# A change to a kernel

A Trainium2 kernel in Tile for eight cores. Each change is traced through the code before it is run; then its result is given, and at the end why.

## The reference

~~~python
import numpy as np
import jax
import jax.numpy as jnp
def _softmax(x, axis=-1):
    return jax.nn.softmax(x, axis=axis)
def _gelu(x):
    return jax.nn.gelu(x, approximate=True)
def _silu(x):
    return jax.nn.silu(x)
def _sigmoid(x):
    return jax.nn.sigmoid(x)
def _layernorm(x, axis=-1, eps=1e-05):
    m = jnp.mean(x, axis=axis, keepdims=True)
    v = jnp.var(x, axis=axis, keepdims=True)
    return (x - m) / jnp.sqrt(v + eps)
def _scatter_add(tgt, idx, src, axis=0):
    return tgt.at[idx].add(src)
def _segment_sum(src, seg, n):
    return jax.ops.segment_sum(src, seg, n)
kernel_name = 'mk_rec_standalone_d1_rec_r8_7e6605'
def setup_float32(seed: int=0):
    np.random.seed(seed)
    _w = jnp.asarray
    def _rec_inputs():
        import jax
        import jax.numpy as jnp
        _rk = jax.random.key(0)
        r_emb_inputs = 7.22013e-05 + 1.00017 * jax.random.normal(jax.random.fold_in(_rk, 1), (2048, 16, 256), jnp.float32)
        return r_emb_inputs
    r_emb_inputs = _rec_inputs()
    def _L0_rec_setup():
        import jax, jax.numpy as jnp
        import numpy as np
        NUM_FIELDS = 16
        EMBED = 256
        BATCH = 256
        NUM_PAIRS = NUM_FIELDS * (NUM_FIELDS - 1) // 2
        key = jax.random.key(0)
        k1, k2, k3 = jax.random.split(key, 3)
        emb_inputs = jax.random.normal(k1, (BATCH, NUM_FIELDS, EMBED), dtype=jnp.float32)
        bound = 1.0 / np.sqrt(NUM_PAIRS)
        weight = jax.random.uniform(k2, (NUM_PAIRS, EMBED, EMBED), dtype=jnp.float32, minval=-bound, maxval=bound)
        bias = jax.random.uniform(k3, (NUM_PAIRS, EMBED), dtype=jnp.float32, minval=-bound, maxval=bound)
        return {'emb_inputs': emb_inputs, 'weight': weight, 'bias': bias}
    _L0_rec_all = _L0_rec_setup()
    _L0_rec_in = {k: v for k, v in _L0_rec_all.items() if k in ('weight', 'bias')}
    del _L0_rec_all
    return {'r_emb_inputs': r_emb_inputs, 'L0_rec_weight': _L0_rec_in['weight'], 'L0_rec_bias': _L0_rec_in['bias']}
def reference_float32(r_emb_inputs, L0_rec_weight, L0_rec_bias):
    import jax
    import jax.numpy as jnp
    def _L0_rec_ref(emb_inputs, weight, bias):
        import jax, jax.numpy as jnp
        import numpy as np
        NUM_FIELDS = 16
        EMBED = 256
        BATCH = 256
        NUM_PAIRS = NUM_FIELDS * (NUM_FIELDS - 1) // 2
        row_idx, col_idx = np.triu_indices(NUM_FIELDS, k=1)
        p = emb_inputs[:, row_idx]
        q = emb_inputs[:, col_idx]
        out = jnp.einsum('bpe,pef->bpf', p, weight) * q + bias
        return out
    y = _L0_rec_ref(r_emb_inputs, L0_rec_weight, L0_rec_bias)
    return y
_drawn_inputs = setup_float32
def setup_float32(seed=0):
    import zlib
    import numpy as np
    out = dict(_drawn_inputs(seed))
    spreads = {}
    factors = {}
    for name, (base, spread) in spreads.items():
        noise = np.random.default_rng([zlib.crc32(name.encode()), seed]).standard_normal(out[name].shape)
        drawn = base * np.exp(spread * noise) if base else spread * noise
        out[name] = jnp.asarray(drawn.astype(out[name].dtype))
    for name, factor in factors.items():
        out[name] = (out[name] * factor).astype(out[name].dtype)
    return out
def setup_inputs():
    return {k: jnp.asarray(v).astype(jnp.bfloat16) for k, v in setup_float32(0).items()}
def reference(**inputs):
    out = reference_float32(**{k: v.astype(jnp.float32) for k, v in inputs.items()})
    return jax.tree.map(lambda v: v.astype(jnp.bfloat16), out)
~~~

## The kernel

This version passes the check below.

~~~python
from concourse import mybir
from concourse.libnrt import (
    PhysicalAddress,
    get_dma_mask_from_physical,
    logical_to_physical_core_id,
)
from concourse.masks import make_identity
F, E, P = 16, 256, 128
PAIRS = [(i, j) for i in range(F) for j in range(i + 1, F)]
NP = len(PAIRS)
BT = 2
CH = 4
ROUNDS = [(0, 2), (2, 2)] + [(p, CH) for p in range(4, NP, CH)]
NR = len(ROUNDS)
NS = 3
NW = 8
AHEAD = 6
NL = 3
BF = mybir.dt.bfloat16
F32 = mybir.dt.float32
MUL, ADD = mybir.AluOpType.mult, mybir.AluOpType.add
NARM = 256
def input_shard_spec():
    return {"r_emb_inputs": (("core_a", "core_b", "hbm"), None, None)}
def segments(p0, n):
    out = []
    for p in range(p0, p0 + n, 2):
        (i0, j0), (i1, j1) = PAIRS[p], PAIRS[p + 1]
        out.append((p, [(0, 2, i0, j0)] if i0 == i1 else [(0, 1, i0, j0), (1, 1, i1, j1)]))
    return out
def blocks(ap):
    return ap.rearrange("p (b n e) -> p b n e", b=BT, e=E)
def kernel(tc, ins, outs):
    nc = tc.nc
    x, w, bias = ins["r_emb_inputs"], ins["L0_rec_weight"], ins["L0_rec_bias"]
    out = outs[0]
    POOL, SP = mybir.EngineType.Pool, mybir.EngineType.SP
    with (
        tc.sbuf_pool(name="const", bufs=1) as const,
        tc.sbuf_pool(name="res", bufs=4) as rpool,
        tc.sbuf_pool(name="tmp", bufs=4) as tpool,
        tc.psum_pool(name="ps", bufs=4) as ps,
        tc.psum_pool(name="psb", bufs=2) as psb,
        tc.psum_pool(name="pst", bufs=2) as pst,
    ):
        bias_sb = const.tile([NP, E], BF, name="bias_sb")
        cuts = [0, 3, 9, F]
        xs = [
            [const.tile([P, f1 - f0, E], BF, name=f"x{b}_{f0}") for f0, f1 in zip(cuts, cuts[1:])]
            for b in range(BT)
        ]
        xT = const.tile([P, F - 1, 2, BT * P], BF, name="xT")
        slots = [
            [const.tile([P, BT * CH * E], BF, name=f"slot{p}_{s}") for s in range(NS)]
            for p in range(1, 8)
        ]
        w0 = const.tile([P, ROUNDS[0][1], 2, E], BF, name="w0")
        wt = [const.tile([P, CH * 2 * E], BF, name=f"wt{k}") for k in range(NW)]
        ident = const.tile([P, P], BF, name="ident")
        def field(b, j, n=1):
            s = max(k for k in range(3) if cuts[k] <= j)
            n = min(n, cuts[s + 1] - j)
            return xs[b][s][:, j - cuts[s] : j - cuts[s] + n], n
        def wview(c):
            if c == 0:
                return w0[:]
            n = ROUNDS[c][1]
            return wt[(c - 1) % NW][:, : n * 2 * E].rearrange("p (n k f) -> p n k f", k=2, f=E)
        def wflat(c):
            return wt[(c - 1) % NW][:, : ROUNDS[c][1] * 2 * E]
        def load_x(eng, b, s):
            eng.dma_start(out=xs[b][s][:], in_=x[b * P : (b + 1) * P, cuts[s] : cuts[s + 1]])
        def load_w(eng, c):
            p0, n = ROUNDS[c]
            eng.dma_start(out=wview(c), in_=w[p0 : p0 + n].rearrange("n (p k) f -> p n k f", k=2))
        make_identity(nc, ident[:])
        done_T = set()
        def transpose_field(i):
            if i in done_T:
                return
            done_T.add(i)
            pt = pst.tile([P, 2, BT * P], BF, name="pt")
            for b in range(BT):
                v = field(b, i)[0][:, 0].rearrange("p (e k) -> p k e", k=2)
                for k in range(2):
                    nc.tensor.transpose(pt[:, k, b * P : (b + 1) * P], v[:, k], ident[:])
            nc.scalar.copy(xT[:, i], pt[:])
        def compute(c, res):
            p0, n = ROUNDS[c]
            wv = wview(c)
            for p, segs in segments(p0, n):
                for _, _, i, _ in segs:
                    transpose_field(i)
                r = p - p0
                bp = psb.tile([P, 2, E], F32, name="bp")
                for h in range(2):
                    nc.tensor.matmul(
                        bp[:, h],
                        lhsT=ident[:NP, p + h : p + h + 1].broadcast_to([NP, P]),
                        rhs=bias_sb[:],
                        start=True,
                        stop=True,
                    )
                bb = tpool.tile([P, 2, E], BF, name="bb")
                nc.scalar.copy(bb[:], bp[:])
                for b in range(BT):
                    acc = ps.tile([P, 2, E], F32, name="acc")
                    for o, m, i, j in segs:
                        for k in range(2):
                            nc.tensor.matmul(
                                acc[:, o : o + m],
                                lhsT=xT[:, i, k, b * P : (b + 1) * P],
                                rhs=wv[:, r + o : r + o + m, k],
                                start=k == 0,
                                stop=k == 1,
                            )
                    t = tpool.tile([P, 2, E], BF, name="t")
                    for o, m, i, j in segs:
                        while m:
                            q, d = field(b, j, m)
                            nc.vector.tensor_tensor(t[:, o : o + d], acc[:, o : o + d], q, MUL)
                            o, m, j = o + d, m - d, j + d
                    nc.vector.tensor_tensor(res[:, b, r : r + 2], t[:], bb[:], ADD)
        with tc.collective(
            replica_groups=[list(range(8))],
            shared_outs=[t[:] for s in slots for t in s] + [t[:] for t in wt],
            sems=7 * NS + NW + NS + NL,
        ) as cc:
            rsem = [cc.sems[r * NS : (r + 1) * NS] for r in range(7)]
            wsem = cc.sems[7 * NS : 7 * NS + NW]
            credit, lsem = cc.sems[7 * NS + NW : -NL], cc.sems[-NL:]
            def announce_w(c):
                cc.wait_inc(wsem[(c - 1) % NW], 16, acquire=[wflat(c)])
            load_x(nc.sync, 0, 0)
            load_x(nc.scalar, 1, 0)
            load_w(nc.sync, 0)
            nc.scalar.dma_start(out=bias_sb[:], in_=bias[:, :])
            load_x(nc.sync, 0, 1)
            load_x(nc.scalar, 1, 1)
            for arm in tc.SwitchCoreId([POOL, SP], n=NARM):
                for c in range(1, AHEAD):
                    if arm.logical % 8 == 0:
                        announce_w(c)
                    else:
                        load_w(nc.sync, c)
            load_x(nc.sync, 0, 2)
            load_x(nc.scalar, 1, 2)
            sent = {}
            for c, (p0, n) in enumerate(ROUNDS):
                size = BT * n * E
                full = rpool.tile([P, BT * CH * E], BF, name="res")
                res = full[:, :size]
                compute(c, blocks(res))
                s = c % NS
                for a, arm in enumerate(tc.SwitchCoreId([POOL, SP], n=NARM)):
                    lg = arm.logical
                    rank, first = lg % 8, lg - lg % 8
                    def target(r):
                        dst = logical_to_physical_core_id(first + r, arm.node_id_4, trn_type="TRN2")
                        pa = PhysicalAddress.from_phys(dst)
                        return pa, get_dma_mask_from_physical(arm.pa.phys, dst)
                    def note(inc, buf=None):
                        entry = sent.setdefault((a, c), [0, []])
                        entry[0] += inc
                        if buf is not None:
                            entry[1].append(buf)
                    def drained(k):
                        inc, held = sent.pop((a, k), (0, []))
                        if inc:
                            cc.wait_inc(lsem[k % NL], inc, acquire_for_writing=held, block_collective=True)
                    def send(r, dst, src, sem):
                        pa, mask = target(r)
                        cc.remote_dma(
                            dst,
                            src,
                            remote_sem=sem,
                            local_sem=lsem[c % NL],
                            pid=pa.pnc,
                            routing_id=pa.rid,
                            dma_engine_mask=mask,
                        )
                        note(mask.bit_count(), src)
                    def signal(r, sem, release):
                        pa, mask = target(r)
                        cc.remote_sem_update(
                            sem,
                            local_sem=lsem[c % NL],
                            pid=pa.pnc,
                            routing_id=pa.rid,
                            dma_engine_mask=mask & -mask,
                            release=release,
                        )
                        note(1)
                    if rank == 0:
                        if c + AHEAD < NR:
                            announce_w(c + AHEAD)
                        order = range(8) if c < 2 else [*range(1, 8), 0]
                        for r in order:
                            src = res if r == 0 else slots[r - 1][s][:, :size]
                            if r:
                                cc.wait_inc(rsem[r - 1][s], 16 if r < 4 else 8, acquire=[src])
                            row = r * BT * P
                            nc.sync.dma_start(
                                out=out[row : row + BT * P, p0 : p0 + n, :].rearrange(
                                    "(b p) n e -> p b n e", p=P
                                ),
                                in_=blocks(src),
                            )
                        drained(c - 2)
                        if c + NS < NR:
                            for r in range(1, 8):
                                rel = [slots[r - 1][s][:, :size]]
                                if r == 1 and c:
                                    rel.append(wflat(c))
                                signal(r, credit[s], rel)
                    else:
                        if c + AHEAD < NR:
                            load_w(nc.sync, c + AHEAD)
                        dst = slots[rank - 1][s][:, :size]
                        if c >= NS:
                            cc.wait_inc(
                                credit[s], 1, acquire_for_writing=[slots[rank - 1][s][:]], block_collective=True
                            )
                        drained(c - 2)
                        send(0, dst, res, rsem[rank - 1][s])
                        if rank == 1:
                            for k in {0: [1, 2, 3], 1: [4, 5, 6]}.get(c, [c + 5]):
                                if k < NR:
                                    send(0, wflat(k), wflat(k), wsem[(k - 1) % NW])
                    if c == NR - 1:
                        drained(c - 1)
                        drained(c)
~~~

## The check

Each version is built for the chip and then run in the instruction-level simulator with its race detector on. The run must end, and the outputs must be finite and agree with the reference within bounds. A version can fail by a data race, a semaphore race, a deadlock, NaN or inf, wrong values, a read of memory that it has not written, or a refusal by the build. The simulator fills memory that was never written with NaN and refuses most reads of bytes that still belong to an earlier tile. Tile gives a tile its slot at its first write; tiles of one tag take their slots in the order in which the code first writes them, while other ready work may be reordered; a deadlock over slots is found when the kernel is built.

## Change 1, to the kernel above

~~~diff
--- before.py
+++ after.py
@@ -14,12 +14,17 @@
 NR = len(ROUNDS)
 NS = 3
 NW = 8
-AHEAD = 6
+GROUPS = [[0, 1]] + [[c] for c in range(2, NR)]
+NOWN = 2
+LOADS = {0: [3, 4], 1: [5, 6], 2: [7, 8]}
+PUSHES = {0: [2], 1: [3, 4], 2: [5, 6], 3: [7, 8]}
+EARLY = 8
 NL = 3
 BF = mybir.dt.bfloat16
 F32 = mybir.dt.float32
 MUL, ADD = mybir.AluOpType.mult, mybir.AluOpType.add
 NARM = 256
+NWARM = 5
 def input_shard_spec():
     return {"r_emb_inputs": (("core_a", "core_b", "hbm"), None, None)}
 def segments(p0, n):
@@ -54,7 +59,9 @@
             [const.tile([P, BT * CH * E], BF, name=f"slot{p}_{s}") for s in range(NS)]
             for p in range(1, 8)
         ]
-        w0 = const.tile([P, ROUNDS[0][1], 2, E], BF, name="w0")
+        w01 = [const.tile([P, ROUNDS[c][1], 2, E], BF, name=f"w_{c}") for c in range(NOWN)]
+        gate = const.tile([P, 8], BF, name="gate")
+        warm = const.tile([P, 512], BF, name="warm")
         wt = [const.tile([P, CH * 2 * E], BF, name=f"wt{k}") for k in range(NW)]
         ident = const.tile([P, P], BF, name="ident")
         def field(b, j, n=1):
@@ -62,29 +69,43 @@
             n = min(n, cuts[s + 1] - j)
             return xs[b][s][:, j - cuts[s] : j - cuts[s] + n], n
         def wview(c):
-            if c == 0:
-                return w0[:]
+            if c < NOWN:
+                return w01[c][:]
             n = ROUNDS[c][1]
-            return wt[(c - 1) % NW][:, : n * 2 * E].rearrange("p (n k f) -> p n k f", k=2, f=E)
+            return wt[(c - NOWN) % NW][:, : n * 2 * E].rearrange("p (n k f) -> p n k f", k=2, f=E)
         def wflat(c):
-            return wt[(c - 1) % NW][:, : ROUNDS[c][1] * 2 * E]
+            return wt[(c - NOWN) % NW][:, : ROUNDS[c][1] * 2 * E]
         def load_x(eng, b, s):
             eng.dma_start(out=xs[b][s][:], in_=x[b * P : (b + 1) * P, cuts[s] : cuts[s + 1]])
         def load_w(eng, c):
             p0, n = ROUNDS[c]
             eng.dma_start(out=wview(c), in_=w[p0 : p0 + n].rearrange("n (p k) f -> p n k f", k=2))
+        nc.vector.memset(warm[:], 0.0)
         make_identity(nc, ident[:])
+        wp = ps.tile([P, 2, E], F32, name="acc")
+        for _ in range(NWARM):
+            nc.tensor.matmul(
+                wp[:].rearrange("p n e -> p (n e)"), lhsT=warm[:, :P], rhs=warm[:], start=True, stop=True
+            )
         done_T = set()
         def transpose_field(i):
             if i in done_T:
                 return
             done_T.add(i)
-            pt = pst.tile([P, 2, BT * P], BF, name="pt")
+            if i:
+                pt = pst.tile([P, 2, BT * P], BF, name="pt")
             for b in range(BT):
+                if not i:
+                    pt = pst.tile([P, 2, BT * P], BF, name="pt")
+                cols = slice(b * P, (b + 1) * P)
                 v = field(b, i)[0][:, 0].rearrange("p (e k) -> p k e", k=2)
                 for k in range(2):
-                    nc.tensor.transpose(pt[:, k, b * P : (b + 1) * P], v[:, k], ident[:])
-            nc.scalar.copy(xT[:, i], pt[:])
+                    nc.tensor.transpose(pt[:, k, cols], v[:, k], ident[:])
+                if not i:
+                    copy = nc.scalar.copy if b else nc.vector.tensor_copy
+                    copy(xT[:, i, :, cols], pt[:, :, cols])
+            if i:
+                nc.scalar.copy(xT[:, i], pt[:])
         def compute(c, res):
             p0, n = ROUNDS[c]
             wv = wview(c)
@@ -130,37 +151,42 @@
             wsem = cc.sems[7 * NS : 7 * NS + NW]
             credit, lsem = cc.sems[7 * NS + NW : -NL], cc.sems[-NL:]
             def announce_w(c):
-                cc.wait_inc(wsem[(c - 1) % NW], 16, acquire=[wflat(c)])
+                cc.wait_inc(wsem[(c - NOWN) % NW], 16, acquire=[wflat(c)])
             load_x(nc.sync, 0, 0)
-            load_x(nc.scalar, 1, 0)
-            load_w(nc.sync, 0)
+            load_w(nc.scalar, 0)
+            load_x(nc.sync, 1, 0)
             nc.scalar.dma_start(out=bias_sb[:], in_=bias[:, :])
+            nc.scalar.copy(gate[:, :4], warm[:, :4])
+            load_w(nc.sync, 1)
             load_x(nc.sync, 0, 1)
-            load_x(nc.scalar, 1, 1)
+            load_x(nc.sync, 1, 1)
             for arm in tc.SwitchCoreId([POOL, SP], n=NARM):
-                for c in range(1, AHEAD):
-                    if arm.logical % 8 == 0:
+                if arm.logical % 8 == 0:
+                    for c in range(NOWN, EARLY + 1):
                         announce_w(c)
-                    else:
-                        load_w(nc.sync, c)
-            load_x(nc.sync, 0, 2)
-            load_x(nc.scalar, 1, 2)
+                else:
+                    load_w(nc.sync, NOWN)
             sent = {}
-            for c, (p0, n) in enumerate(ROUNDS):
-                size = BT * n * E
-                full = rpool.tile([P, BT * CH * E], BF, name="res")
-                res = full[:, :size]
-                compute(c, blocks(res))
-                s = c % NS
+            for g, group in enumerate(GROUPS):
+                res = {}
+                for c in group:
+                    full = rpool.tile([P, BT * CH * E], BF, name="res")
+                    res[c] = full[:, : BT * ROUNDS[c][1] * E]
+                    compute(c, blocks(res[c]))
+                    if c == 0:
+                        for b in range(BT):
+                            nc.vector.memset(xs[b][2][:, 0, :1], 0.0)
+                            load_x(nc.scalar, b, 2)
                 for a, arm in enumerate(tc.SwitchCoreId([POOL, SP], n=NARM)):
                     lg = arm.logical
                     rank, first = lg % 8, lg - lg % 8
+                    sem = lsem[g % NL]
                     def target(r):
                         dst = logical_to_physical_core_id(first + r, arm.node_id_4, trn_type="TRN2")
                         pa = PhysicalAddress.from_phys(dst)
                         return pa, get_dma_mask_from_physical(arm.pa.phys, dst)
                     def note(inc, buf=None):
-                        entry = sent.setdefault((a, c), [0, []])
+                        entry = sent.setdefault((a, g), [0, []])
                         entry[0] += inc
                         if buf is not None:
                             entry[1].append(buf)
@@ -168,65 +194,86 @@
                         inc, held = sent.pop((a, k), (0, []))
                         if inc:
                             cc.wait_inc(lsem[k % NL], inc, acquire_for_writing=held, block_collective=True)
-                    def send(r, dst, src, sem):
+                    def send(r, dst, src, rsem):
                         pa, mask = target(r)
                         cc.remote_dma(
                             dst,
                             src,
-                            remote_sem=sem,
-                            local_sem=lsem[c % NL],
+                            remote_sem=rsem,
+                            local_sem=sem,
                             pid=pa.pnc,
                             routing_id=pa.rid,
                             dma_engine_mask=mask,
                         )
                         note(mask.bit_count(), src)
-                    def signal(r, sem, release):
+                    def signal(r, rsem, release):
                         pa, mask = target(r)
                         cc.remote_sem_update(
-                            sem,
-                            local_sem=lsem[c % NL],
+                            rsem,
+                            local_sem=sem,
                             pid=pa.pnc,
                             routing_id=pa.rid,
                             dma_engine_mask=mask & -mask,
                             release=release,
                         )
                         note(1)
-                    if rank == 0:
-                        if c + AHEAD < NR:
-                            announce_w(c + AHEAD)
-                        order = range(8) if c < 2 else [*range(1, 8), 0]
-                        for r in order:
-                            src = res if r == 0 else slots[r - 1][s][:, :size]
-                            if r:
-                                cc.wait_inc(rsem[r - 1][s], 16 if r < 4 else 8, acquire=[src])
-                            row = r * BT * P
+                    def land(r, c):
+                        return slots[r - 1][c % NS][:, : BT * ROUNDS[c][1] * E]
+                    def store(r, c, src):
+                        p0, n = ROUNDS[c]
+                        row = r * BT * P
+                        for b0, b1 in [(0, 1), (1, 2)] if c == r == 0 else [(0, BT)]:
                             nc.sync.dma_start(
-                                out=out[row : row + BT * P, p0 : p0 + n, :].rearrange(
+                                out=out[row + b0 * P : row + b1 * P, p0 : p0 + n, :].rearrange(
                                     "(b p) n e -> p b n e", p=P
                                 ),
-                                in_=blocks(src),
+                                in_=blocks(src)[:, b0:b1],
                             )
-                        drained(c - 2)
-                        if c + NS < NR:
+                    loads = LOADS.get(g, [g + 6])
+                    if rank == 0:
+                        if g not in LOADS:
+                            for k in loads:
+                                if k < NR:
+                                    announce_w(k)
+                        if g == 0:
+                            for c in group:
+                                store(0, c, res[c])
+                        for c in group:
                             for r in range(1, 8):
-                                rel = [slots[r - 1][s][:, :size]]
-                                if r == 1 and c:
-                                    rel.append(wflat(c))
-                                signal(r, credit[s], rel)
+                                src = land(r, c)
+                                cc.wait_inc(rsem[r - 1][c % NS], 16 if r < 4 else 8, acquire=[src])
+                                store(r, c, src)
+                            if g:
+                                store(0, c, res[c])
+                        drained(g - 2)
+                        for c in group:
+                            if c + NS < NR:
+                                for r in range(1, 8):
+                                    rel = [land(r, c)]
+                                    if r == 1 and c >= NOWN:
+                                        rel.append(wflat(c))
+                                    signal(r, credit[c % NS], rel)
                     else:
-                        if c + AHEAD < NR:
-                            load_w(nc.sync, c + AHEAD)
-                        dst = slots[rank - 1][s][:, :size]
-                        if c >= NS:
-                            cc.wait_inc(
-                                credit[s], 1, acquire_for_writing=[slots[rank - 1][s][:]], block_collective=True
-                            )
-                        drained(c - 2)
-                        send(0, dst, res, rsem[rank - 1][s])
+                        if g in LOADS:
+                            c = group[0]
+                            nc.sync.dma_start(out=gate[:, 4:8], in_=res[c][:, :4])
+                        for k in loads:
+                            if k < NR:
+                                load_w(nc.sync, k)
+                        drained(g - 2)
+                        for c in group:
+                            if c >= NS:
+                                cc.wait_inc(
+                                    credit[c % NS],
+                                    1,
+                                    acquire_for_writing=[slots[rank - 1][c % NS][:]],
+                                    block_collective=True,
+                                )
+                            send(0, land(rank, c), res[c], rsem[rank - 1][c % NS])
                         if rank == 1:
-                            for k in {0: [1, 2, 3], 1: [4, 5, 6]}.get(c, [c + 5]):
+                            for k in PUSHES.get(g, [g + 5]):
                                 if k < NR:
-                                    send(0, wflat(k), wflat(k), wsem[(k - 1) % NW])
-                    if c == NR - 1:
-                        drained(c - 1)
-                        drained(c)
+                                    send(0, wflat(k), wflat(k), wsem[(k - NOWN) % NW])
+                    if g == len(GROUPS) - 1:
+                        drained(g - 1)
+                        drained(g)
~~~

### Trace

1. The hunks in order, without judgement.
   - Constants: `AHEAD` gives way to `GROUPS`, `NOWN = 2`, `LOADS`, `PUSHES`, `EARLY = 8`, and `NWARM = 5` is added.
   - Tiles: `w0` becomes `w01`, with `gate` and `warm` new in SBUF. The index into `wt` and `wsem` becomes `(c - NOWN) % NW`.
   - Warm-up: a memset of `warm` and five matmuls into one `acc` tile.
   - `transpose_field`: field 0 takes two `pt` tiles, and its copies are split between VectorE and ScalarE.
   - Preamble: loads move between queues. Rank 0 announces rounds 2 to 8, and other ranks load only round 2.
   - Main loop: it runs over groups, with `lsem` indexed by `g`. The x loads of cut 2 move after compute of round 0.
   - Arms: rank 0 announces in the loop only for `g` from 3. Other ranks load from `LOADS`, behind a DMA into `gate`, and rank 1 pushes from `PUSHES`.

2. Counts. `NP` is 120, so `ROUNDS` has 2 + 29 = 31 entries. `GROUPS` has 30, and group g from 1 upward holds round g + 1. Loads are 2 (preamble), 3,4 / 5,6 / 7,8 at g = 0, 1, 2, then g + 6 up to 30 at g = 24. Every round from 2 to 30 is loaded once. Pushes are 2 / 3,4 / 5,6 / 7,8, then g + 5 up to 30 at g = 25, so each is pushed once and after its load.

3. Space. Per partition: slots 21 x 4096 = 86016, `wt` 32768, `xs` 16384, `xT` 15360, `res` 16384, `bb` and `t` 8192, `w01` 4096, `bias_sb` 512, `ident` 256, `warm` 1024, `gate` 16. The sum is 181008 bytes, well under the roughly 208 KiB usable. PSUM stays at 4 + 2 + 2 = 8 banks.

4. Warm-up and transposes. The memset `nc.vector.memset(warm[:], 0.0)` precedes both the matmul reads and the copy `gate[:, :4]`. The output is 512 fp32, exactly one 2 KiB bank, with `start=True` each time, and nothing reads it. For field 0 each `pt` has both `k` halves of its `cols` written, and the copy reads only `pt[:, :, cols]`. The two copies fill disjoint columns of `xT`, so no unwritten byte is read.

5. Moved x loads. Does anything read cut 2 (fields 9 to 15) before it lands? Round 0 is pairs (0,1),(0,2), and the memset plus load come right after it. Round 1 is (0,3),(0,4), in cut 1. Later reads follow `load_x(nc.scalar, b, 2)` in program order, and Tile orders both the memset before the load and the load before those reads.

6. Does a `wt` reload overwrite a source still being sent? Load 10 reuses slot 0 at g = 4. Round 2 was pushed at g = 0 and drained by `drained(g - 2)` at g = 2. Load 11 comes at g = 5, after round 3's push at g = 1 was drained at g = 3. In the steady state, push k at g = k - 5 is drained at k - 3, while load k + 8 comes at g = k + 2. The drain always comes first.

7. Does a push overwrite rank 0's weights before rank 0 has used them? Push k = 10 at g = 5 (round 6) lands on round 2's slot. The credit for round 2, whose release includes `wflat(2)`, was awaited at round 5. In general push c + 4 lands over round c - 4, and the credit awaited at round c covers c - 3. That is ordered.

8. `res` has four buffers. Group 0 takes two, and round 4 (g = 3) needs round 0's buffer, which `drained(0)` at g = 2 frees on the senders. On rank 0 the store of round 0 is tracked locally. `lsem[g % 3]` is reused at g = 3, after its drain at g = 2. These counts hold.

9. The preamble announcements. Rank 0 now runs `for c in range(NOWN, EARLY + 1): announce_w(c)`, which waits for 16 on the `wsem` of rounds 2, 3, 4, 5, 6, 7 and 8 before any group. Which rank 1 step meets each wait?
   - Round 2: pushed at g = 0.
   - Rounds 3 and 4: pushed at g = 1 (round 2). `c >= NS` is false for 0, 1 and 2, so no credit is needed.
   - Rounds 5 and 6: pushed at g = 2, which is round 3. Here `3 >= NS` holds, so `cc.wait_inc(credit[0], 1, ..., block_collective=True)` comes before `send` and before the pushes.
   - Rounds 7 and 8: pushed at g = 3, round 4, behind `credit[1]` as well.

10. Who raises `credit[0]` for the first time? Only rank 0's `signal(r, credit[c % NS], rel)` in group 0, inside the arm of that group. It stands after the preamble arm, after the `rsem` waits and after the stores of round 0. The chain is therefore:
    - rank 0's preamble waits for push 5;
    - push 5 waits behind `credit[0]` on rank 1;
    - `credit[0]` waits for rank 0's group 0 arm;
    - that arm stands behind the preamble arm.

11. Can the group 0 arm start while the preamble arm is still waiting? The arms of `SwitchCoreId([POOL, SP])` run on the Pool and SP streams, and both reach rank 0's preamble arm before its group 0 arm. If the wait is on Pool, the credit signals queue behind it, should Pool issue them. If it is on SP, the stores issued by `nc.sync` queue behind it, and the signal's release of `land(r, c)` needs those stores to have read the slot. Either placement holds up the credit. PE cannot take the wait, because its instructions lie outside the arms and are common to all ranks.

12. Could rank 1's pushes slip ahead of the credit wait? It is marked `block_collective=True` and written before the sends in the same arm. Group 2's arm is also the only place that pushes 5 and 6. The Trainium skill describes engines as independent instruction streams joined only by semaphores, and before push 5 nothing raises rank 0's `wsem[3]`.

13. Comparison with the constants of the earlier code. It announced 1 to 5 in the preamble, pushed by rank 1 at rounds 0 and 1 as `[1, 2, 3]` and `[4, 5, 6]`. Neither round waits for a credit. Announcement 8 came at round 2, after rank 0 had sent the credits of round 0. The new `EARLY = 8` extends the preamble past the credit-free pushes, which now end at round 4. The in-loop announcements from g = 3 do close: announcing g + 6 needs the push at g + 1, which waits for the credit of round g - 1, sent at g - 2.

14. Remaining places, briefly. The `gate[:, 4:8]` DMA reads a computed `res[c]` and stays within SBUF. The split store for `c == r == 0` covers both batch halves. The last group drains g - 1 and g.

15. Weighing. No race or unwritten read turned up in steps 3 to 8 and 14. The fault of steps 9 to 12 is a circular wait between rank 0 and rank 1 that does not depend on timing: rank 0 would clear rounds 2, 3 and 4 and then wait for round 5 without end. The other ranks would stop at their own round 3 credits. The forecast is a hang.

Verdict before the run: it deadlocks (chance of passing: 5 in 100).

### Result

The version passed the check.

## Why change 1 passed

A near version read memory that it had not written, or went out of bounds:

~~~text
concourse.bass_interp.WorkerFailure: Worker process crashed during simulation: 2 (exit code 1)
Worker 2 raised RuntimeError: Attempt to read data for sbuf tensor wt7_152 (id: 46) accessed memory that's uninitialized
~~~

From that version to this one:

~~~diff
--- before.py
+++ after.py
@@ -230,5 +230,5 @@
                                 in_=blocks(src)[:, b0:b1],
                             )
-                    loads = LOADS.get(g, [g + 1 + 6])
+                    loads = LOADS.get(g, [g + 6])
                     if rank == 0:
                         if g not in LOADS:
@@ -272,5 +272,5 @@
                             send(0, land(rank, c), res[c], rsem[rank - 1][c % NS])
                         if rank == 1:
-                            for k in PUSHES.get(g, [g + 1 + 5]):
+                            for k in PUSHES.get(g, [g + 5]):
                                 if k < NR:
                                     send(0, wflat(k), wflat(k), wsem[(k - NOWN) % NW])
~~~

The riskiest line is the preamble loop `for c in range(NOWN, EARLY + 1): announce_w(c)`, which declares counts for rounds 2 to 8 before rank 0 has sent a credit. It holds because `announce_w` calls `cc.wait_inc` without `block_collective=True`. That call only declares a coming count and executes nothing; rank 0's later accesses to `wflat(c)` wait. Rank 0 can therefore compute round 2, and later round 3, as each tile arrives, store rounds 0 and 1, and signal `credit[0]`. Rank 1 then passes its round 3 wait and pushes 5 and 6.

The index arithmetic must also fit. From g = 3, group g holds round g + 1, and the tables end at 8, so `[g + 6]` starts at 9 and `[g + 5]` at g = 4 starts at 9.

The near version used `[g + 1 + 6]` and `[g + 1 + 5]`: at g = 3 the load is 10, and no rank loads round 9. Round 9 lives in `wt[(9 - 2) % 8]`, which is `wt7`, whose first use this is. The message names `wt7_152` as uninitialized on worker 2. On every rank the first read of `wt7` in the code is a matmul of round 9, and nothing writes that tile before it. The rule comes from the code and the message: the formula must continue the table without a gap.

On a chip. No chip run of this version is shown, and a pass in the simulator leaves that open.

The trace in hindsight. Step 9 opens the error: it says the loop "waits for 16 on" seven `wsem` slots "before any group". Steps 10, 11, 13 and 15 build the circle on that; step 12 is true by itself. It was assumed that a `cc.wait_inc` stalls Pool or SP where it is written. The printed code separates two forms: `cc.wait_inc(wsem[(c - NOWN) % NW], 16, acquire=[wflat(c)])` names only a buffer, while the credit and drain waits add `block_collective=True`. If every call stalled, that flag would have nothing to add.

Step 13's reading of `EARLY = 8` as past a limit falls with it. Step 11's claim that either stream holds up the credit falls too. So does its claim that PE cannot take the wait: the matmuls that read `wview(c)` after the join are the accesses that wait for the announced count.

Step 2 did count the loads and pushes correctly, each of rounds 2 to 30 once, which is the very point where the near version broke. Step 7 speaks of "round c - 4" as the overwritten round for push c + 4, which is right for eight slots. Step 3's total of 181008 bytes recounts correctly.

To carry over. When a table of early rounds is followed by a formula, check that the formula's first value is one past the table's last. Before calling a `cc.wait_inc` part of a cycle, check whether it carries `block_collective=True` and, if not, which later work waits for its count.
